# A change to a kernel

A Trainium2 kernel in raw Bass. Each change is traced through the code before it is run; then its result is given, and at the end why.

## The inputs

The reference program's inputs, by name, type and shape:

~~~text
x: float32 [128, 128, 256]
adj: int32 [128, 128, 128]
L0_gnn_weight: float32 [3, 256, 256]
L0_gnn_w_ih: float32 [768, 256]
L0_gnn_w_hh: float32 [768, 256]
L0_gnn_b_ih: float32 [768]
L0_gnn_b_hh: float32 [768]
L1_gnn_W: float32 [256, 256]
L1_gnn_a: float32 [1, 512]
~~~

## The kernel

This version passes the check below. Parts that the changes do not touch are left out, as marked.

~~~python
from contextlib import ExitStack
import concourse.bass as bass
from concourse import mybir
F32 = mybir.dt.float32
F32R = mybir.dt.float32r
F16 = mybir.dt.float16
I32 = mybir.dt.int32
ALU = mybir.AluOpType
ACT = mybir.ActivationFunctionType
AX_X = mybir.AxisListType.X
AX_XY = mybir.AxisListType.XY
AX_XYZ = mybir.AxisListType.XYZ
P = 128
D = 256
KC = D // P
GROUP = 4
T = GROUP * P
LAYERS = 3
GATES = 3 * KC
ALPHA = 0.2
EPS = 1e-5
MASKED = -1e30
HSCALE = 2048.0
NSCALE = 16.0
VSCALE = 16.0
PSCALE = 16384.0
# ... lines 27 to 30 left out
SIDE = {
# ... lines 32 to 72 left out
    (5, 7): [("split_gnn", 1, 1), ("first_transpose", 1, 0, 1), ("first_transpose", 1, 1, 1), ("apply_att", 0, 0)],
    (1, 6): [("scores", 0, -1)],
    (3, 6): [("scores", 1, -1)],
    (4, 1): [("softmax", 1, -1)],
# ... lines 77 to 82 left out
    24: [("neighbours", 0, 0)],
    28: [("neighbours", 0, 1)],
}
HEAD = [("apply_gnn", 1), ("split_gnn", 1), ("first_transpose", 1, 0),
        ("first_transpose", 1, 1)]
# ... lines 88 to 103 stand in the diff
    return p * 4 + 2 * a + c + 1
def per_graph(p, a, b):
    return p * 8 + 4 * a + b + 1
def per_gate(p, a, layer, c):
# ... lines 108 to 113 stand in the diff
    if not (isinstance(count, int) and count < 1):
        engine.wait_ge(semaphore, count)
def graph_blocks(nc, x, adj, weight, w_ih, w_hh, b_ih, b_hh, att_w, att_a, out):
    graphs = x.shape[0]
    pairs = graphs // (2 * GROUP)
    assert x.shape[1:] == (P, D) and weight.shape[0] == LAYERS and graphs == pairs * 2 * GROUP
    ctx = ExitStack()
    with ctx:
        def sb(name, shape, dtype):
            return ctx.enter_context(nc.sbuf_tensor(name, shape, dtype))
        def sem(name):
            return ctx.enter_context(nc.semaphore(name))
        ident = sb("ident", [P, P], F32)
        wi_hi = sb("wi_hi", [P, LAYERS, KC, 3 * D], F16)
# ... lines 128 to 132 left out
        c12 = sb("c12", [P, 2, D], F32)
# ... lines 134 to 140 left out
        down_gate, down_half, down_att = (down[:, i:i + 1] for i in range(3))
        consts = sb("consts", [P, 4, GROUP], F32)
        quarter, per_d, eps, minus_half = (consts[:, i, :] for i in range(4))
        def both(name, shape, dtype):
            return [sb(f"{name}{a}", shape, dtype) for a in range(2)]
# ... lines 146 to 149 left out
        ht = both("ht", [P, KC, T], F32)
# ... lines 151 to 153 left out
        relu_gnn = sb("relu_gnn", [P, GROUP, D], F32)
        def bank(name):
            return ctx.enter_context(nc.psum_tensor(name, [P, 512], F32))
        nb_bank, t_bank = bank("nb_bank"), bank("t_bank")
        KINDS = ("gnn", "att")
        stats = {k: sb(f"stats_{k}", [P, GROUP, 6], F32) for k in KINDS}
        ln_all = {k: sb(f"ln_{k}", [P, 11, GROUP], F32) for k in KINDS}
        ln = {k: [ln_all[k][:, i, :] for i in range(11)] for k in KINDS}
# ... lines 162 to 164 left out
        adj_s_ready, first_h_lo_ready = sem("adj_s_ready"), sem("first_h_lo_ready")
        stats_ready = {k: sem(f"stats_{k}_ready") for k in KINDS}
        ln_step = {k: sem(f"ln_step_{k}") for k in KINDS}
        LN_STEPS = 10
        nb_hi_ready, nb_lo_ready, nb_done, x1_ready = sem("nb_hi_ready"), sem("nb_lo_ready"), sem("nb_done"), sem("x1_ready")
# ... lines 170 to 172 left out
        out_v = out.rearrange("(n b) t d -> n t b d", b=GROUP)
        adj_v = adj.rearrange("(n b) s t -> n s b t", b=GROUP)
        def dram_group(view, index):
            return view[bass.ds(index, 1)].rearrange("n t b d -> (n t) b d")
# ... lines 177 to 219 left out
        def norm_factors(pool, kind, p, a, last_read):
            base = (per_group(p, a) - 1) * LN_STEPS
            st = stats[kind]
            total, gap, m2, gap2, gap2_4, m2_d, var, rstd, scaled, shift, var_eps = ln[kind]
            step = ln_step[kind]
            pool.wait_ge(stats_ready[kind], per_group(p, a))
            wait_reached(pool, last_read, per_group(p, a) - 1)
            nc.gpsimd.tensor_tensor(total, st[:, :, 1], st[:, :, 4], ALU.add).then_inc(step, 1)
            nc.gpsimd.tensor_tensor(gap, st[:, :, 1], st[:, :, 4], ALU.subtract).then_inc(step, 1)
            nc.gpsimd.tensor_tensor(m2, st[:, :, 2], st[:, :, 5], ALU.add).then_inc(step, 1)
            pool.wait_ge(step, base + 2)
            nc.gpsimd.tensor_tensor(scaled, total, minus_half, ALU.mult)
            nc.gpsimd.tensor_tensor(gap2, gap, gap, ALU.mult).then_inc(step, 1)
            pool.wait_ge(step, base + 3)
            nc.gpsimd.tensor_tensor(m2_d, m2, per_d, ALU.mult).then_inc(step, 1)
            pool.wait_ge(step, base + 4)
            nc.gpsimd.tensor_tensor(gap2_4, gap2, quarter, ALU.mult).then_inc(step, 1)
            pool.wait_ge(step, base + 6)
            nc.gpsimd.tensor_tensor(var, gap2_4, m2_d, ALU.add).then_inc(step, 1)
            pool.wait_ge(step, base + 7)
            nc.gpsimd.tensor_tensor(var_eps, var, eps, ALU.add).then_inc(step, 1)
            pool.wait_ge(step, base + 8)
            nc.gpsimd.tensor_tensor(rstd, var_eps, minus_half, ALU.pow).then_inc(step, 1)
            pool.wait_ge(step, base + 9)
            nc.gpsimd.tensor_tensor(shift, scaled, rstd, ALU.mult).then_inc(step, 1)
        def products(bank_ap, terms, start=True, stop=True):
            todo = [m for w_hi, w_lo, d_hi, d_lo in terms for m in ((w_hi, d_hi), (w_hi, d_lo), (w_lo, d_hi))]
            for i, (w, d) in enumerate(todo):
                last = nc.tensor.matmul(bank_ap, w, d, start=start and i == 0,
                                        stop=stop and i == len(todo) - 1)
            return last
# ... lines 251 to 278 left out
        with ExitStack() as setup:
            def tmp(name, shape, dtype=F32):
                return setup.enter_context(nc.sbuf_tensor(name, shape, dtype))
# ... lines 282 to 301 left out
            hi_ready = setup.enter_context(nc.semaphore("hi_ready"))
# ... lines 303 to 340 left out
            with nc.Block() as block:
# ... lines 342 to 432 left out
                def _(dve):
# ... lines 434 to 466 left out
                    def fill(n, *which):
# ... lines 468 to 471 left out
                        hi, lo, scale = split_target(*which)
# ... lines 473 to 494 left out
        x_res = both("x_res", [P, GROUP, D], F32)
        x_out = both("x_out", [P, GROUP, D], F32)
        adj_att = both("adj_att", [P, GROUP, P], I32)
        u_hi = both("u_hi", [P, GROUP, D], F16)
        u_lo = both("u_lo", [P, GROUP, D], F16)
        s12 = both("s12", [P, GROUP, 2], F32)
        row_scale = both("row_scale", [P, GROUP], F32)
        relu_att = sb("relu_att", [P, GROUP, D], F32)
        dot_terms = sb("dot_terms", [P, GROUP, 2, D], F32)
        vt_hi = sb("vt_hi", [P, KC, T], F16)
        vt_lo = sb("vt_lo", [P, KC, T], F16)
        hn_b = [sb(f"hn_b{c}", [P, T], F32) for c in range(2)]
# ... lines 507 to 511 left out
        score = sb("score", [P, GROUP, P], F32)
        prob = sb("prob", [P, GROUP, P], F32)
        prob_s = sb("prob_s", [P, 2, GROUP, P], F16)
        pt_s = sb("pt_s", [P, 2, GROUP, P], F16)
        row_max = sb("row_max", [P, GROUP], F32)
        minus_max = sb("minus_max", [P, GROUP], F32)
        row_sum = sb("row_sum", [P, GROUP], F32)
        row_inv = sb("row_inv", [P, GROUP], F32)
        row_live = sb("row_live", [P, GROUP], F32)
        hn_bank, r_bank, in_bank, z_bank = bank("hn_bank"), bank("r_bank"), bank("in_bank"), bank("z_bank")
# ... lines 522 to 533 stand in the diff
        hn_done, r_done, in_done = sem("hn_done"), sem("r_done"), sem("in_done")
        res_t_done = sem("res_t_done")
        gather_done, s2_done, attend_done = sem("gather_done"), sem("s2_done"), sem("attend_done")
        pt_landed = [sem(f"pt_landed{a}") for a in range(2)]
        hn_ready, tanh_r_ready, n_ready, tanh_z_ready = (sem("hn_ready"), sem("tanh_r_ready"), sem("n_ready"),
                                                         sem("tanh_z_ready"))
        ht_hi_ready = sem("ht_hi_ready")
        relu_att_ready = sem("relu_att_ready")
        u_hi_ready, vt_hi_ready, prob_ready, prob_hi_ready = (sem("u_hi_ready"), sem("vt_hi_ready"),
                                                               sem("prob_ready"), sem("prob_hi_ready"))
        rn_ready, n_pre_ready, diff_ready, zdiff_ready, h_ready = (sem("rn_ready"), sem("n_pre_ready"),
                                                                   sem("diff_ready"), sem("zdiff_ready"),
                                                                   sem("h_ready"))
        ht_lo_ready = sem("ht_lo_ready")
        u_lo_ready, vt_lo_ready, prob_lo_ready = sem("u_lo_ready"), sem("vt_lo_ready"), sem("prob_lo_ready")
        dots_ready = sem("dots_ready")
        mask_ready, sum_ready, leaky_ready, masked_ready, max_ready, minus_max_ready = (
            sem("mask_ready"), sem("sum_ready"), sem("leaky_ready"), sem("masked_ready"), sem("max_ready"),
            sem("minus_max_ready"))
        inv_ready, row_scale_ready, out_ready = sem("inv_ready"), sem("row_scale_ready"), sem("out_ready")
# ... lines 554 to 561 left out
        def all_pairs(engine, gate, side):
# ... lines 563 to 566 left out
            with engine.Fori(1, pairs - 1) as p:
                slots(p, gate, side)
            slots(pairs - 1, gate, side)
            for stage, *which in TAIL:
                if stage in side:
                    side[stage](pairs - 1, *which)
        with nc.Block() as block:
            @block.sync
            def _(sp):
                def store(p, a):
# ... lines 577 to 582 stand in the diff
                    sp.dma_start(x_res[a][:], dram_group(x_v, index)).then_inc(x_res_loaded[a], 16)
                    wait_reached(sp, mask_ready, per_group(p - 1, a))
                    sp.dma_start(adj_att[a][:], dram_group(adj_v, index)).then_inc(adj_att_loaded[a], 16)
                def transpose(p, a, layer, c):
                    sp.wait_ge(ht_lo_ready, per_later_layer(p, a, layer, c))
                    sp.sem_inc(sp_step, 1)
                    sp.dma_start_transpose(h_s[a][:, c].rearrange("p s b t -> p (s b) t"),
                                           ht_s[layer % 2][a][:, c].rearrange("p s t -> p (s t)")).then_inc(
                                               h_landed[layer - 1][a][c], 16)
                def probs_transpose(p, a):
                    sp.wait_ge(prob_lo_ready, per_group(p, a))
                    sp.sem_inc(sp_step, 1)
                    wait_reached(sp, gather_done, per_chunk(p, a, 0) - 1)
                    sp.sem_inc(sp_step, 1)
                    sp.dma_start_transpose(pt_s[:].rearrange("p s b t -> p (s b) t"),
# ... lines 598 to 607 stand in the diff
                    n = per_gate(p, a, layer, c)
                    row = {"hn": 4, "r": 0, "in": 4, "z": 2}[name] + c
                    cols = slice(row * P, (row + 1) * P)
                    from_h = [(wh_hi[:, k, cols], wh_lo[:, k, cols], ht_s[layer % 2][a][:, k, 0, :],
# ... lines 612 to 614 left out
                    if name == "hn":
                        if c == 0 and layer == 0:
                            for k in range(KC):
                                pe.wait_ge(first_ht_landed[a][k], per_load(p))
                        elif c == 0:
                            pe.wait_ge(ht_lo_ready, per_later_layer(p, a, layer, 1))
                        wait_reached(pe, hn_ready, n - 1)
                        products(hn_bank[:], from_h).then_inc(hn_done, 1)
                    elif name == "r":
                        wait_reached(pe, tanh_r_ready, n - 1)
                        products(r_bank[:], from_h, stop=False)
                        if c == 0:
                            pe.wait_ge(nb_lo_ready, per_gate(p, a, layer, 1))
                        products(r_bank[:], from_nb, start=False).then_inc(r_done, 1)
                    elif name == "in":
                        wait_reached(pe, n_pre_ready, n - 1)
                        products(in_bank[:], from_nb).then_inc(in_done, 1)
                    else:
                        wait_reached(pe, tanh_z_ready, n - 1)
                        products(z_bank[:], from_h + from_nb).then_inc(z_done, 1)
                def columns_of(source, b):
# ... lines 636 to 698 stand in the diff
                    n = per_gate(p, a, layer, c)
                    if name == "hn":
                        act.wait_ge(hn_done, n)
                        wait_reached(act, rn_ready, n - 2)
                        nc.scalar.activation(hn_b[c][:], hn_bank[:], ACT.Identity,
                                             bias=b_hn[:, c:c + 1], scale=down_gate).then_inc(hn_ready, 1)
                    elif name == "r":
                        act.wait_ge(r_done, n)
                        wait_reached(act, rn_ready, n - 2)
                        nc.scalar.activation(tanh_r[c][:], r_bank[:], ACT.Tanh, bias=b_rz[:, c:c + 1],
                                             scale=down_half).then_inc(tanh_r_ready, 1)
                    elif name == "z":
                        act.wait_ge(n_pre_ready, n)
                        wait_reached(act, h_ready, n - 2)
                        nc.scalar.activation(n_out[c][:], n_pre[c][:], ACT.Tanh,
                                             bias=bih[:, 4 + c:5 + c]).then_inc(n_ready, 1)
                        act.wait_ge(z_done, n)
                        wait_reached(act, zdiff_ready, n - 2)
                        nc.scalar.activation(tanh_z[c][:], z_bank[:], ACT.Tanh, bias=b_rz[:, 2 + c:3 + c],
                                             scale=down_half).then_inc(tanh_z_ready, 1)
# ... lines 719 to 722 left out
                def apply_att(p, a):
# ... lines 724 to 727 left out
                def split_att(p, a):
                    wait_reached(act, gather_done, per_chunk(p, 0, 0) - 1)
                    act.wait_ge(relu_att_ready, per_group(p, a))
                    nc.scalar.activation(u_hi[a][:], relu_att[:], ACT.Copy, scale=HSCALE).then_inc(u_hi_ready, 1)
                def softmax(p, a):
                    act.wait_ge(minus_max_ready, per_group(p, a))
                    for b in range(GROUP):
                        last = nc.scalar.activation(prob[:, b, :], score[:, b, :], ACT.Exp,
                                                    bias=minus_max[:, b:b + 1], accum_out=row_sum[:, b:b + 1])
                    last.then_inc(prob_ready, 1)
                def split_probs(p, a):
                    act.wait_ge(prob_ready, per_group(p, a))
                    if a == 1:
                        act.wait_ge(pt_landed[0], per_load(p))
# ... lines 742 to 758 stand in the diff
                    n = per_gate(p, a, layer, c)
                    if name == "r":
                        dve.wait_ge(hn_ready, n)
                        dve.wait_ge(tanh_r_ready, n)
                        wait_reached(dve, n_ready, n - 2)
                        nc.vector.scalar_tensor_tensor(n_pre[c][:], tanh_r[c][:], 1.0, hn_b[c][:], ALU.add,
                                                       ALU.mult).then_inc(rn_ready, 1)
                    elif name == "in":
                        dve.wait_ge(rn_ready, n)
                        dve.wait_ge(in_done, n)
                        nc.vector.scalar_tensor_tensor(n_pre[c][:], in_bank[:], down_gate, n_pre[c][:], ALU.mult,
                                                       ALU.add).then_inc(n_pre_ready, 1)
                def update(p, a, layer, c):
                    n = per_gate(p, a, layer, c)
                    dve.wait_ge(n_ready, n)
                    wait_reached(dve, h_ready, n - 2)
                    if layer == 0:
                        dve.wait_ge(ht_ready, per_chunk(p, a, c))
                    nc.vector.scalar_tensor_tensor(diff[c][:], ht[a][:, c, :], 1.0 / HSCALE if layer == 0 else 1.0,
                                                   n_out[c][:], ALU.mult, ALU.subtract).then_inc(diff_ready, 1)
                    dve.wait_ge(diff_ready, n)
                    dve.wait_ge(tanh_z_ready, n)
                    nc.vector.scalar_tensor_tensor(diff[c][:], tanh_z[c][:], 1.0, diff[c][:], ALU.add,
                                                   ALU.mult).then_inc(zdiff_ready, 1)
                    dve.wait_ge(zdiff_ready, n)
                    nc.vector.scalar_tensor_tensor(ht[a][:, c, :], diff[c][:], 0.5, n_out[c][:], ALU.mult,
                                                   ALU.add).then_inc(h_ready, 1)
                def split_state(p, a, layer, c):
                    q = layer % 2
                    dve.wait_ge(ht_hi_ready, per_later_layer(p, a, layer, c))
                    nc.vector.scalar_tensor_tensor(ht_s[q][a][:, c, 1, :], ht[a][:, c, :], HSCALE, ht_s[q][a][:, c, 0, :],
# ... lines 790 to 802 stand in the diff
                    wait_reached(dve, gather_done, per_chunk(p, 0, 0) - 1)
                    nc.vector.scalar_tensor_tensor(u_lo[a][:], relu_att[:], HSCALE, u_hi[a][:], ALU.mult,
                                                   ALU.subtract).then_inc(u_lo_ready, 1)
                def dots(p, a, half):
                    for b in (2 * half, 2 * half + 1):
                        for i in range(2):
                            last = nc.vector.tensor_tensor_reduce(dot_terms[:, b, i, :], relu_att[:, b, :],
                                                                  c12[:, i, :], 1.0, 0.0, ALU.mult, ALU.add,
                                                                  s12[a][:, b, i:i + 1])
                    if half == 1:
                        last.then_inc(dots_ready, 1)
                def scores(p, a):
                    n = per_group(p, a)
                    dve.wait_ge(adj_att_loaded[a], per_load(p))
                    wait_reached(dve, prob_lo_ready, n - 1)
                    nc.vector.tensor_scalar(prob[:], adj_att[a][:], 0.0, MASKED, ALU.is_equal,
# ... lines 819 to 825 stand in the diff
                    nc.vector.scalar_tensor_tensor(score[:], score[:], ALPHA, score[:], ALU.mult,
                                                   ALU.max).then_inc(leaky_ready, 1)
                    dve.wait_ge(leaky_ready, n)
                    dve.wait_ge(mask_ready, n)
                    nc.vector.tensor_tensor(score[:], score[:], prob[:], ALU.add).then_inc(masked_ready, 1)
                    dve.wait_ge(masked_ready, n)
                    nc.vector.tensor_reduce(row_max[:], score[:], AX_X, ALU.max).then_inc(max_ready, 1)
                    dve.wait_ge(max_ready, n)
                    nc.vector.tensor_scalar(minus_max[:], row_max[:], -1.0, None, ALU.mult).then_inc(minus_max_ready, 1)
                def split_probs(p, a):
                    n = per_group(p, a)
                    dve.wait_ge(prob_ready, n)
                    nc.vector.tensor_scalar(row_live[:], row_max[:], 0.5 * MASKED, down_att, ALU.is_gt, ALU.mult)
                    nc.vector.reciprocal(row_inv[:], row_sum[:]).then_inc(inv_ready, 1)
                    dve.wait_ge(inv_ready, n)
                    nc.vector.tensor_tensor(row_scale[a][:], row_live[:], row_inv[:],
                                            ALU.mult).then_inc(row_scale_ready, 1)
# ... lines 843 to 872 stand in the diff
                    pool.wait_ge(first_ht_landed[a][c], per_load(p))
# ... lines 874 to 885 stand in the diff
    import numpy as _np
    import concourse.bacc as _bacc
    from concourse import mybir as _mybir
    from concourse.bass_utils import run_bass_kernel_spmd as _run
# ... lines 890 to 899 left out
~~~

## The check

Each version is built for the chip and then run in the instruction-level simulator with its race detector on. The run must end, and the outputs must be finite and agree with the reference within bounds. A version can fail by a data race, a semaphore race, a deadlock, NaN or inf, wrong values, a read of memory that it has not written, or a refusal by the build. The simulator fills memory that was never written with NaN and refuses most reads of bytes that still belong to an earlier tile.

## Change 1, to the kernel above

~~~diff
--- before.py
+++ after.py
@@ -88,16 +88,22 @@
 LAST_SLOT_SIDE = {
     (5, 0): [("residual", 0, 0, 0), ("update", 0, 2, 1, 0)],
     (5, 1): [("gather", 1, 1, -1), ("attend", 1, 0, -1)],
-    (5, 2): [("residual", 0, 1, 0), ("stats_att", 0, 0)],
+    (5, 2): [("residual", 0, 1, 0), ("stats_att", 0, 0), ("tail_norm", 0, 0)],
     (5, 3): [("attend", 1, 1, -1), ("load_att", 1, 0), ("store", 1, -1)],
-    (5, 4): [("update", 1, 2, 0, 0), ("apply_att", 0, 0)],
-    (5, 5): [("split_att", 0, 0)],
+    (5, 4): [("update", 1, 2, 0, 0), ("tail_apply", 0, 0), ("tail_u_hi", 0, 0), ("tail_dots", 0, 0, 0)],
+    (5, 5): [("tail_mask", 0, 0)],
+    (5, 6): [("tail_dots", 0, 1, 0)],
 }
-TAIL = [("update", 1, 2, 1), ("residual", 1, 0), ("residual", 1, 1), ("stats_att", 1), ("dots", 0, 0),
-        ("dots", 0, 1), ("scores", 0), ("apply_att", 1), ("split_att", 1), ("softmax", 0), ("dots", 1, 0),
-        ("dots", 1, 1), ("split_probs", 0), ("probs_transpose", 0), ("scores", 1), ("gather", 0, 0), ("gather", 0, 1),
-        ("softmax", 1), ("attend", 0, 0), ("split_probs", 1), ("probs_transpose", 1), ("attend", 0, 1), ("store", 0), ("gather", 1, 0),
-        ("gather", 1, 1), ("attend", 1, 0), ("attend", 1, 1), ("store", 1)]
+TAIL = [("update", 1, 2, 1), ("residual", 1, 0), ("tail_row", 0, 0), ("tail_row", 0, 1), ("residual", 1, 1),
+        ("stats_att", 1), ("tail_norm", 1), ("tail_mask", 1), ("tail_apply", 1), ("tail_u_hi", 1),
+        ("tail_scores", 0, 0), ("tail_softmax", 0, 0), ("tail_dots", 1, 0), ("tail_row", 1, 0), ("tail_dots", 1, 1),
+        ("tail_row", 1, 1), ("tail_probs", 0, 0), ("tail_pt_hi", 0, 0), ("tail_scores", 0, 1), ("tail_softmax", 0, 1),
+        ("tail_scores", 1, 0), ("tail_softmax", 1, 0), ("tail_pt_lo", 0, 0), ("tail_probs", 0, 1), ("tail_pt_hi", 0, 1),
+        ("tail_scores", 1, 1), ("tail_softmax", 1, 1), ("tail_u_lo", 0), ("tail_pt_lo", 0, 1), ("tail_probs", 1, 0),
+        ("tail_pt_hi", 1, 0), ("tail_gather", 0, 0), ("tail_pt_lo", 1, 0), ("tail_gather", 0, 1), ("tail_probs", 1, 1),
+        ("tail_pt_hi", 1, 1), ("tail_u_lo", 1), ("tail_scale", 0), ("tail_attend", 0, 0), ("tail_pt_lo", 1, 1),
+        ("tail_attend", 0, 1), ("tail_gather", 1, 0), ("tail_gather", 1, 1), ("tail_scale", 1), ("tail_store", 0, 0),
+        ("tail_store", 0, 1), ("tail_attend", 1, 0), ("tail_attend", 1, 1), ("tail_store", 1, 0), ("tail_store", 1, 1)]
 def per_group(p, a):
     return p * 2 + a + 1
 def per_chunk(p, a, c):
@@ -108,6 +114,8 @@
     return p * 12 + 4 * layer + 2 * a + c + 1
 def per_later_layer(p, a, layer, c):
     return p * 8 + 4 * (layer - 1) + 2 * a + c + 1
+def per_half(a, half):
+    return 2 * a + half + 1
 def per_load(p):
     return p * 16 + 16
 def wait_reached(engine, semaphore, count):
@@ -522,12 +530,30 @@
         w_bank, s_bank = bank("w_bank"), bank("s_bank")
         def after_gates(p):
             return isinstance(p, int) and p == pairs - 1
-        def scores_bank(p, a):
-            return (s_bank, hn_bank)[a] if after_gates(p) else t_bank
-        def gather_bank(p, half):
-            return (s_bank, r_bank if after_gates(p) else w_bank)[half]
-        def attend_bank(p, half):
-            return (z_bank, nb_bank)[half] if after_gates(p) else (s_bank, w_bank)[half]
+        def residual_bank(p, a, c):
+            return in_bank if after_gates(p) and a == 1 and c == 1 else t_bank
+        attention_banks = (s_bank, w_bank)
+        tail_row_banks = (s_bank, hn_bank)
+        tail_prob_banks = ((r_bank, t_bank), (z_bank, nb_bank))
+        tail_gather_banks = ((s_bank, w_bank), (hn_bank, in_bank))
+        tail_attend_banks = ((r_bank, t_bank), (s_bank, w_bank))
+        tail_relu = (relu_att, relu_gnn)
+        tail_score = (score, hn_b[0][:].rearrange("p (b t) -> p b t", b=GROUP))
+        tail_prob = (prob, hn_b[1][:].rearrange("p (b t) -> p b t", b=GROUP))
+        tail_pt = (pt_s, prob_s)
+        tail_max, tail_neg, tail_sum, tail_inv, tail_live = (both(f"tail_{what}", [P, GROUP], F32) for what in
+                                                             ("max", "neg", "sum", "inv", "live"))
+        tail_relu_ready, tail_dots_ready, tail_mask_ready = (sem("tail_relu_ready"), sem("tail_dots_ready"),
+                                                             sem("tail_mask_ready"))
+        tail_norm_step, tail_norm_ready, tail_row_done = (sem("tail_norm_step"), sem("tail_norm_ready"),
+                                                          sem("tail_row_done"))
+        tail_masked_ready, tail_sum_ready, tail_leaky_ready = (sem("tail_masked_ready"), sem("tail_sum_ready"),
+                                                               sem("tail_leaky_ready"))
+        tail_max_ready, tail_neg_ready, tail_prob_ready = (sem("tail_max_ready"), sem("tail_neg_ready"),
+                                                           sem("tail_prob_ready"))
+        tail_var_ready, tail_rstd_ready = sem("tail_var_ready"), sem("tail_rstd_ready")
+        tail_turned, tail_pt_hi_ready, tail_pt_lo_ready, tail_inv_ready = (
+            sem("tail_turned"), sem("tail_pt_hi_ready"), sem("tail_pt_lo_ready"), sem("tail_inv_ready"))
         x_res_loaded = [sem(f"x_res_loaded{a}") for a in range(2)]
         adj_att_loaded = [sem(f"adj_att_loaded{a}") for a in range(2)]
         out_stored = [sem(f"out_stored{a}") for a in range(2)]
@@ -577,6 +603,11 @@
                     index = sp.snap(p * 2 + a)
                     sp.wait_ge(out_ready, per_chunk(p, a, 1))
                     sp.dma_start(dram_group(out_v, index), x_out[a][:]).then_inc(out_stored[a], 16)
+                def tail_store(p, a, half):
+                    sp.wait_ge(out_ready, per_chunk(p, a, half))
+                    graphs = slice(2 * half, 2 * half + 2)
+                    sp.dma_start(dram_group(out_v, 2 * p + a)[:, graphs, :], x_out[a][:, graphs, :]).then_inc(
+                        out_stored[a], 16)
                 def load_att(p, a):
                     index = sp.snap(p * 2 + a)
                     wait_reached(sp, out_ready, per_chunk(p - 1, a, 1))
@@ -598,10 +629,11 @@
                                            prob_s[:].rearrange("p s b t -> p (s b t)")).then_inc(pt_landed[a], 16)
                 all_pairs(sp, lambda *step: None, {
                     "load_gnn": lambda p, a: load_gnn(sp, p, a), "store": store, "load_att": load_att,
+                    "tail_store": tail_store,
                     "probs_transpose": probs_transpose,
                     "transpose": transpose, "first_transpose": lambda *which: first_transpose_sp(sp, *which)})
                 for a in range(2):
-                    sp.wait_ge(out_stored[a], per_load(pairs - 1))
+                    sp.wait_ge(out_stored[a], per_load(pairs - 2) + 32)
             @block.tensor
             def _(pe):
                 def gate(p, a, layer, name, c):
@@ -636,63 +668,89 @@
                     return source[:, b * P:(b + 1) * P]
                 def residual(p, a, c):
                     pe.wait_ge(h_ready, per_gate(p, a, LAYERS - 1, c))
-                    wait_reached(pe, x1_ready, per_chunk(p, a, c) - 1)
+                    if not (after_gates(p) and a == 1 and c == 1):
+                        wait_reached(pe, x1_ready, per_chunk(p, a, c) - 1)
                     if a == 0 and c == 0:
                         wait_reached(pe, sum_ready, per_group(p - 1, 1))
+                    if after_gates(p) and a == 1 and c == 1:
+                        pe.wait_ge(n_pre_ready, per_gate(p, 1, LAYERS - 1, 1))
                     for b in range(GROUP):
-                        last = nc.tensor.transpose(t_bank[:, b * P:(b + 1) * P], ht[a][:, c, b * P:(b + 1) * P], ident[:])
+                        last = nc.tensor.transpose(residual_bank(p, a, c)[:, b * P:(b + 1) * P],
+                                                   ht[a][:, c, b * P:(b + 1) * P], ident[:])
                     last.then_inc(res_t_done, 1)
                 def scores(p, a):
                     pe.wait_ge(dots_ready, per_group(p, a))
-                    if after_gates(p) and a == 1:
-                        pe.wait_ge(hn_ready, per_gate(p, 1, LAYERS - 1, 1))
-                    elif after_gates(p):
-                        pe.wait_ge(out_ready, per_chunk(p - 1, 1, 0))
-                    elif a == 1:
+                    if a == 1:
                         pe.wait_ge(sum_ready, per_group(p, 0))
                     else:
                         pe.wait_ge(x1_ready, per_chunk(p, 1, 1))
                     for b in range(GROUP):
-                        last = nc.tensor.transpose(scores_bank(p, a)[:, b * P:(b + 1) * P],
+                        last = nc.tensor.transpose(t_bank[:, b * P:(b + 1) * P],
                                                    s12[a][:, b, 1:2].broadcast_to([P, P]), ident[:])
                     last.then_inc(s2_done, 1)
-                def gather(p, a, half):
-                    n = per_chunk(p, a, half)
-                    pe.wait_ge(u_lo_ready, per_group(p, a))
-                    pe.wait_ge(pt_landed[a], per_load(p))
-                    if after_gates(p) and half == 1:
-                        pe.wait_ge(tanh_r_ready, per_gate(p, 1, LAYERS - 1, 1))
-                        if a == 1:
-                            pe.wait_ge(vt_lo_ready, n - 2)
-                    elif not after_gates(p):
-                        wait_reached(pe, out_ready, n - 2 + (half == 0))
-                    else:
-                        pe.wait_ge(sum_ready, per_group(p, a))
+                def gather_products(banks, pt, a, half):
                     for k in range(KC):
                         for i in range(2):
                             b = 2 * half + i
-                            target = gather_bank(p, half)[:, (2 * k + i) * P:(2 * k + i + 1) * P]
+                            target = banks[half][:, (2 * k + i) * P:(2 * k + i + 1) * P]
                             cols = slice(k * P, (k + 1) * P)
                             last = products(target, [(u_hi[a][:, b, cols], u_lo[a][:, b, cols],
-                                                      pt_s[:, 0, b, :], pt_s[:, 1, b, :])])
-                    last.then_inc(gather_done, 1)
-                def attend(p, a, half):
-                    n = per_chunk(p, a, half)
-                    pe.wait_ge(vt_lo_ready, n)
-                    if after_gates(p) and a == 0:
-                        pe.wait_ge(tanh_z_ready, per_gate(p, 1, LAYERS - 1, 1))
-                        pe.wait_ge(nb_lo_ready, per_gate(p, 1, LAYERS - 1, 1))
-                    elif after_gates(p):
-                        pe.wait_ge(out_ready, n - 2)
+                                                      pt[:, 0, b, :], pt[:, 1, b, :])])
+                    return last
+                def gather(p, a, half):
+                    pe.wait_ge(u_lo_ready, per_group(p, a))
+                    pe.wait_ge(pt_landed[a], per_load(p))
+                    wait_reached(pe, out_ready, per_chunk(p, a, 0) - 1)
+                    gather_products(attention_banks, pt_s, a, half).then_inc(gather_done, 1)
+                def attend_products(banks, half):
                     for i in range(2):
                         nodes = slice((2 * half + i) * P, (2 * half + i + 1) * P)
-                        last = products(attend_bank(p, half)[:, i * D:(i + 1) * D],
+                        last = products(banks[half][:, i * D:(i + 1) * D],
                                         [(vt_hi[:, k, nodes], vt_lo[:, k, nodes], wa_hi[:, k, :], wa_lo[:, k, :])
                                          for k in range(KC)])
-                    last.then_inc(attend_done, 1)
+                    return last
+                def attend(p, a, half):
+                    pe.wait_ge(vt_lo_ready, per_chunk(p, a, half))
+                    attend_products(attention_banks, half).then_inc(attend_done, 1)
+                def tail_row(p, a, half):
+                    pe.wait_ge(tail_dots_ready, per_half(a, half))
+                    if a == 0:
+                        pe.wait_ge(out_ready, per_chunk(p - 1, 1, 0))
+                    else:
+                        pe.wait_ge(hn_ready, per_gate(p, 1, LAYERS - 1, 1))
+                    for b in (2 * half, 2 * half + 1):
+                        last = nc.tensor.transpose(tail_row_banks[a][:, b * P:(b + 1) * P],
+                                                   s12[a][:, b, 1:2].broadcast_to([P, P]), ident[:])
+                    last.then_inc(tail_row_done, 1)
+                def tail_probs(p, a, half):
+                    pe.wait_ge(tail_prob_ready, per_half(a, half))
+                    if half == 0:
+                        pe.wait_ge(tanh_z_ready if a else tanh_r_ready, per_gate(p, 1, LAYERS - 1, 1))
+                    elif a == 0:
+                        pe.wait_ge(x1_ready, per_chunk(p, 1, 0))
+                    else:
+                        pe.wait_ge(nb_lo_ready, per_gate(p, 1, LAYERS - 1, 1))
+                    for b in (2 * half, 2 * half + 1):
+                        last = nc.tensor.transpose(tail_prob_banks[a][half][:, b * P:(b + 1) * P], tail_prob[a][:, b, :],
+                                                   ident[:])
+                    last.then_inc(tail_turned, 1)
+                def tail_gather(p, a, half):
+                    pe.wait_ge(u_lo_ready, per_group(p, a))
+                    pe.wait_ge(tail_pt_lo_ready, per_half(a, half))
+                    if half == 0:
+                        pe.wait_ge(tail_sum_ready, per_half(a, 1))
+                    elif a == 0:
+                        pe.wait_ge(out_ready, per_chunk(p - 1, 1, 1))
+                    else:
+                        pe.wait_ge(x1_ready, per_chunk(p, 1, 1))
+                    gather_products(tail_gather_banks[a], tail_pt[a], a, half).then_inc(gather_done, 1)
+                def tail_attend(p, a, half):
+                    pe.wait_ge(vt_lo_ready, per_chunk(p, a, half))
+                    attend_products(tail_attend_banks[a], half).then_inc(attend_done, 1)
                 all_pairs(pe, gate, {
                     "residual": residual, "neighbours": lambda *which: neighbours_pe(pe, *which), "gather": gather,
-                    "scores": scores, "attend": attend})
+                    "scores": scores, "attend": attend, "tail_row": tail_row, "tail_probs": tail_probs,
+                    "tail_gather": tail_gather, "tail_attend": tail_attend})
             @block.scalar
             def _(act):
                 def gate(p, a, layer, name, c):
@@ -742,17 +800,52 @@
                     else:
                         wait_reached(act, pt_landed[1], per_load(p - 1))
                     nc.scalar.activation(prob_s[:, 0], prob[:], ACT.Copy, scale=PSCALE).then_inc(prob_hi_ready, 1)
-                def gather(p, a, half):
+                def evict_gather(banks, p, a, half):
                     act.wait_ge(gather_done, per_chunk(p, a, half))
                     wait_reached(act, attend_done, per_chunk(p, a, 0) - 1)
                     nc.scalar.activation(vt_hi[:, :, 2 * P * half:2 * P * (half + 1)],
-                                         gather_bank(p, half)[:].rearrange("p (k t) -> p k t", k=KC), ACT.Copy,
+                                         banks[half][:].rearrange("p (k t) -> p k t", k=KC), ACT.Copy,
                                          scale=VSCALE / (HSCALE * PSCALE)).then_inc(vt_hi_ready, 1)
+                def gather(p, a, half):
+                    evict_gather(attention_banks, p, a, half)
+                def tail_gather(p, a, half):
+                    evict_gather(tail_gather_banks[a], p, a, half)
+                def tail_apply(p, a):
+                    act.wait_ge(tail_norm_ready, a + 1)
+                    if a == 0:
+                        act.wait_ge(u_lo_ready, per_group(p, 0) - 1)
+                        act.wait_ge(dots_ready, per_group(p, 0) - 1)
+                    else:
+                        act.wait_ge(first_h_lo_ready, per_group(p, 1))
+                    rstd, shift = ln["att"][7], ln["att"][9]
+                    for b in range(GROUP):
+                        last = nc.scalar.activation(tail_relu[a][:, b, :], x_res[a][:, b, :], ACT.Relu,
+                                                    bias=shift[:, b:b + 1], scale=rstd[:, b:b + 1])
+                        if b % 2 == 1:
+                            last.then_inc(tail_relu_ready, 1)
+                def tail_u_hi(p, a):
+                    act.wait_ge(gather_done, per_chunk(p, 0, 0) - 1)
+                    act.wait_ge(tail_relu_ready, per_half(a, 1))
+                    nc.scalar.activation(u_hi[a][:], tail_relu[a][:], ACT.Copy, scale=HSCALE).then_inc(u_hi_ready, 1)
+                def tail_softmax(p, a, half):
+                    act.wait_ge(tail_neg_ready, per_half(a, half))
+                    for b in (2 * half, 2 * half + 1):
+                        last = nc.scalar.activation(tail_prob[a][:, b, :], tail_score[a][:, b, :], ACT.Exp,
+                                                    bias=tail_neg[a][:, b:b + 1], accum_out=tail_sum[a][:, b:b + 1])
+                    last.then_inc(tail_prob_ready, 1)
+                def tail_pt_hi(p, a, half):
+                    act.wait_ge(tail_turned, per_half(a, half))
+                    act.wait_ge(gather_done, per_chunk(p, 0, 0) - 1)
+                    graphs = slice(2 * half, 2 * half + 2)
+                    nc.scalar.activation(tail_pt[a][:, 0, graphs, :],
+                                         tail_prob_banks[a][half][:].rearrange("p (b t) -> p b t", b=GROUP)[:, graphs, :],
+                                         ACT.Copy, scale=PSCALE).then_inc(tail_pt_hi_ready, 1)
                 all_pairs(act, gate, {
                     "apply_gnn": lambda p, a: apply_gnn(act, p, a), "apply_att": apply_att, "split_state": split_state,
                     "neighbours": lambda *which: neighbours_act(act, *which), "split_att": split_att,
                     "gather": gather, "softmax": softmax,
-                    "split_probs": split_probs})
+                    "split_probs": split_probs, "tail_gather": tail_gather, "tail_apply": tail_apply,
+                    "tail_u_hi": tail_u_hi, "tail_softmax": tail_softmax, "tail_pt_hi": tail_pt_hi})
             @block.vector
             def _(dve):
                 def gate(p, a, layer, name, c):
@@ -790,13 +883,16 @@
                                                    ALU.mult, ALU.subtract).then_inc(ht_lo_ready, 1)
                 def stats_att(p, a):
                     dve.wait_ge(x1_ready, per_chunk(p, a, 1))
-                    wait_reached(dve, ln_step["att"], (per_group(p, a) - 1) * LN_STEPS)
+                    if after_gates(p) and a == 1:
+                        dve.wait_ge(tail_norm_ready, 1)
+                    else:
+                        wait_reached(dve, ln_step["att"], (per_group(p, a) - 1) * LN_STEPS)
                     statistics("att", x_res[a])
                 def residual(p, a, c):
                     dve.wait_ge(x_res_loaded[a], per_load(p))
                     dve.wait_ge(res_t_done, per_chunk(p, a, c))
                     part = x_res[a][:, :, c * P:(c + 1) * P]
-                    nc.vector.tensor_tensor(part, part, t_bank[:].rearrange("p (b t) -> p b t", b=GROUP),
+                    nc.vector.tensor_tensor(part, part, residual_bank(p, a, c)[:].rearrange("p (b t) -> p b t", b=GROUP),
                                             ALU.add).then_inc(x1_ready, 1)
                 def split_att(p, a):
                     dve.wait_ge(u_hi_ready, per_group(p, a))
@@ -819,7 +915,7 @@
                                             ALU.mult).then_inc(mask_ready, 1)
                     dve.wait_ge(s2_done, n)
                     wait_reached(dve, prob_ready, n - 1)
-                    nc.vector.tensor_tensor(score[:], scores_bank(p, a)[:].rearrange("p (b t) -> p b t", b=GROUP),
+                    nc.vector.tensor_tensor(score[:], t_bank[:].rearrange("p (b t) -> p b t", b=GROUP),
                                             s12[a][:, :, 0:1].broadcast_to([P, GROUP, P]),
                                             ALU.add).then_inc(sum_ready, 1)
                     dve.wait_ge(sum_ready, n)
@@ -843,30 +939,119 @@
                     dve.wait_ge(prob_hi_ready, n)
                     nc.vector.scalar_tensor_tensor(prob_s[:, 1], prob[:], PSCALE, prob_s[:, 0], ALU.mult,
                                                    ALU.subtract).then_inc(prob_lo_ready, 1)
-                def gather(p, a, half):
+                def evict_gather(banks, p, a, half):
                     dve.wait_ge(vt_hi_ready, per_chunk(p, a, half))
                     part = slice(2 * P * half, 2 * P * (half + 1))
                     nc.vector.scalar_tensor_tensor(vt_lo[:, :, part],
-                                                   gather_bank(p, half)[:].rearrange("p (k t) -> p k t", k=KC),
+                                                   banks[half][:].rearrange("p (k t) -> p k t", k=KC),
                                                    VSCALE / (HSCALE * PSCALE), vt_hi[:, :, part],
                                                    ALU.mult, ALU.subtract).then_inc(vt_lo_ready, 1)
-                def attend(p, a, half):
+                def finish(banks, p, a, half):
                     dve.wait_ge(attend_done, per_chunk(p, a, half))
                     dve.wait_ge(row_scale_ready, per_group(p, a))
                     wait_reached(dve, out_stored[a], per_load(p - 1))
                     for i in range(2):
                         b = 2 * half + i
                         last = nc.vector.scalar_tensor_tensor(
-                            x_out[a][:, b, :], attend_bank(p, half)[:, i * D:(i + 1) * D],
+                            x_out[a][:, b, :], banks[half][:, i * D:(i + 1) * D],
                             row_scale[a][:, b:b + 1], x_res[a][:, b, :], ALU.mult, ALU.add)
                     last.then_inc(out_ready, 1)
+                def gather(p, a, half):
+                    evict_gather(attention_banks, p, a, half)
+                def attend(p, a, half):
+                    finish(attention_banks, p, a, half)
+                def tail_gather(p, a, half):
+                    evict_gather(tail_gather_banks[a], p, a, half)
+                def tail_attend(p, a, half):
+                    finish(tail_attend_banks[a], p, a, half)
+                def tail_norm(p, a):
+                    base = 5 * a
+                    st = stats["att"]
+                    total, gap, m2, gap2_4, m2_d, var_eps = (ln["att"][i] for i in (0, 1, 2, 4, 5, 10))
+                    rstd, shift = ln["att"][7], ln["att"][9]
+                    dve.wait_ge(stats_ready["att"], per_group(p, a))
+                    if a == 0:
+                        dve.wait_ge(relu_att_ready, per_group(p, 0) - 1)
+                    else:
+                        dve.wait_ge(tail_relu_ready, per_half(0, 1))
+                    nc.vector.tensor_tensor(gap, st[:, :, 1], st[:, :, 4], ALU.subtract).then_inc(tail_norm_step, 1)
+                    nc.vector.tensor_tensor(m2, st[:, :, 2], st[:, :, 5], ALU.add).then_inc(tail_norm_step, 1)
+                    dve.wait_ge(tail_norm_step, base + 1)
+                    nc.vector.scalar_tensor_tensor(gap2_4, gap, 0.25, gap, ALU.mult, ALU.mult).then_inc(tail_norm_step, 1)
+                    dve.wait_ge(tail_norm_step, base + 2)
+                    nc.vector.tensor_scalar(m2_d, m2, 1.0 / D, EPS, ALU.mult, ALU.add).then_inc(tail_norm_step, 1)
+                    dve.wait_ge(tail_norm_step, base + 4)
+                    nc.vector.tensor_tensor(var_eps, gap2_4, m2_d, ALU.add).then_inc(tail_var_ready, 1)
+                    nc.vector.tensor_tensor(total, st[:, :, 1], st[:, :, 4], ALU.add).then_inc(tail_norm_step, 1)
+                    dve.wait_ge(tail_norm_step, base + 5)
+                    dve.wait_ge(tail_rstd_ready, a + 1)
+                    nc.vector.scalar_tensor_tensor(shift, total, -0.5, rstd, ALU.mult, ALU.mult).then_inc(tail_norm_ready, 1)
+                def tail_dots(p, a, half):
+                    dve.wait_ge(tail_relu_ready, per_half(a, half))
+                    for b in (2 * half, 2 * half + 1):
+                        for i in range(2):
+                            last = nc.vector.tensor_tensor_reduce(dot_terms[:, b, i, :], tail_relu[a][:, b, :],
+                                                                  c12[:, i, :], 1.0, 0.0, ALU.mult, ALU.add,
+                                                                  s12[a][:, b, i:i + 1])
+                    last.then_inc(tail_dots_ready, 1)
+                def tail_mask(p, a):
+                    dve.wait_ge(adj_att_loaded[a], per_load(p))
+                    if a == 0:
+                        dve.wait_ge(prob_lo_ready, per_group(p, 0) - 1)
+                    else:
+                        dve.wait_ge(rn_ready, per_gate(p, 1, LAYERS - 1, 1))
+                    nc.vector.tensor_scalar(tail_prob[a][:], adj_att[a][:], 0.0, MASKED, ALU.is_equal,
+                                            ALU.mult).then_inc(tail_mask_ready, 1)
+                def tail_scores(p, a, half):
+                    n = per_half(a, half)
+                    graphs = slice(2 * half, 2 * half + 2)
+                    mask, e = tail_prob[a][:, graphs, :], tail_score[a][:, graphs, :]
+                    dve.wait_ge(tail_mask_ready, a + 1)
+                    dve.wait_ge(tail_dots_ready, n)
+                    nc.vector.tensor_tensor(mask, mask, s12[a][:, graphs, 0:1].broadcast_to([P, 2, P]),
+                                            ALU.add).then_inc(tail_masked_ready, 1)
+                    dve.wait_ge(tail_masked_ready, n)
+                    dve.wait_ge(tail_row_done, per_half(a, 1))
+                    if a == 0:
+                        dve.wait_ge(prob_ready, per_group(p, 0) - 1)
+                    nc.vector.tensor_tensor(e, tail_row_banks[a][:].rearrange("p (b t) -> p b t", b=GROUP)[:, graphs, :],
+                                            mask, ALU.add).then_inc(tail_sum_ready, 1)
+                    dve.wait_ge(tail_sum_ready, n)
+                    nc.vector.scalar_tensor_tensor(e, e, ALPHA, e, ALU.mult, ALU.max).then_inc(tail_leaky_ready, 1)
+                    dve.wait_ge(tail_leaky_ready, n)
+                    nc.vector.tensor_reduce(tail_max[a][:, graphs], e, AX_X, ALU.max).then_inc(tail_max_ready, 1)
+                    dve.wait_ge(tail_max_ready, n)
+                    nc.vector.tensor_scalar(tail_neg[a][:, graphs], tail_max[a][:, graphs], -1.0, None,
+                                            ALU.mult).then_inc(tail_neg_ready, 1)
+                def tail_pt_lo(p, a, half):
+                    graphs = slice(2 * half, 2 * half + 2)
+                    dve.wait_ge(tail_pt_hi_ready, per_half(a, half))
+                    nc.vector.scalar_tensor_tensor(
+                        tail_pt[a][:, 1, graphs, :],
+                        tail_prob_banks[a][half][:].rearrange("p (b t) -> p b t", b=GROUP)[:, graphs, :], PSCALE,
+                        tail_pt[a][:, 0, graphs, :], ALU.mult, ALU.subtract).then_inc(tail_pt_lo_ready, 1)
+                def tail_u_lo(p, a):
+                    dve.wait_ge(u_hi_ready, per_group(p, a))
+                    nc.vector.scalar_tensor_tensor(u_lo[a][:], tail_relu[a][:], HSCALE, u_hi[a][:], ALU.mult,
+                                                   ALU.subtract).then_inc(u_lo_ready, 1)
+                def tail_scale(p, a):
+                    dve.wait_ge(tail_prob_ready, per_half(a, 1))
+                    nc.vector.tensor_scalar(tail_live[a][:], tail_max[a][:], 0.5 * ALPHA * MASKED, down_att, ALU.is_gt,
+                                            ALU.mult)
+                    nc.vector.reciprocal(tail_inv[a][:], tail_sum[a][:]).then_inc(tail_inv_ready, 1)
+                    dve.wait_ge(tail_inv_ready, a + 1)
+                    nc.vector.tensor_tensor(row_scale[a][:], tail_live[a][:], tail_inv[a][:],
+                                            ALU.mult).then_inc(row_scale_ready, 1)
                 all_pairs(dve, gate, {
                     "stats_gnn": lambda p, a: stats_gnn(dve, p, a), "split_gnn": lambda p, a: split_gnn(dve, p, a),
                     "stats_att": stats_att,
                     "update": update, "split_state": split_state,
                     "residual": residual, "split_att": split_att, "dots": dots,
                     "neighbours": lambda *which: neighbours_dve(dve, *which), "gather": gather, "scores": scores,
-                    "split_probs": split_probs, "attend": attend})
+                    "split_probs": split_probs, "attend": attend, "tail_norm": tail_norm, "tail_dots": tail_dots,
+                    "tail_mask": tail_mask, "tail_scores": tail_scores, "tail_pt_lo": tail_pt_lo,
+                    "tail_u_lo": tail_u_lo, "tail_scale": tail_scale, "tail_gather": tail_gather,
+                    "tail_attend": tail_attend})
             @block.gpsimd
             def _(pool):
                 def whole_state(p, a, c):
@@ -874,12 +1059,16 @@
                     wait_reached(pool, res_t_done, per_chunk(p - 1, a, c))
                     nc.gpsimd.tensor_tensor(ht[a][:, c, :], ht_s[0][a][:, c, 0, :], ht_s[0][a][:, c, 1, :],
                                             ALU.add).then_inc(ht_ready, 1)
+                def tail_norm(p, a):
+                    pool.wait_ge(tail_var_ready, a + 1)
+                    nc.gpsimd.tensor_tensor(ln["att"][7], ln["att"][10], minus_half, ALU.pow).then_inc(tail_rstd_ready, 1)
                 whole_state(0, 0, 0)
                 whole_state(0, 0, 1)
                 all_pairs(pool, lambda *step: None, {
                     "first_transpose": whole_state,
                     "stats_gnn": lambda p, a: norm_factors(pool, "gnn", p, a, relu_gnn_ready),
-                    "stats_att": lambda p, a: norm_factors(pool, "att", p, a, relu_att_ready)})
+                    "stats_att": lambda p, a: after_gates(p) or norm_factors(pool, "att", p, a, relu_att_ready),
+                    "tail_norm": tail_norm})
 _INS = ["x", "adj", "L0_gnn_weight", "L0_gnn_w_ih", "L0_gnn_w_hh", "L0_gnn_b_ih", "L0_gnn_b_hh", "L1_gnn_W",
         "L1_gnn_a"]
 def kernel(**inputs):
~~~

### Trace

1. Hunks in order.
 - LAST_SLOT_SIDE and TAIL: the last pair gets its own tail_* stages.
 - `per_half(a, half)`: counts 1 to 4.
 - Banks: fixed banks for ordinary pairs, tail tables for the last pair. The aliases are `tail_relu`=(relu_att, relu_gnn), `tail_score`=(score, hn_b[0]), `tail_prob`=(prob, hn_b[1]) and `tail_pt`=(pt_s, prob_s). Ten [P, 4] F32 tiles and 17 semaphores are new.
 - SP: half stores and a new final wait count.
 - PE: residual(1,1) goes to in_bank; tail_row, tail_probs, tail_gather and tail_attend are added.
 - ACT: tail_apply, tail_u_hi, tail_softmax, tail_pt_hi, tail_gather.
 - DVE: tail_norm, tail_dots, tail_mask, tail_scores, tail_pt_lo, tail_u_lo, tail_scale, and the evictions.
 - Pool: only the pow for the last pair; `norm_factors` is skipped there.

2. Ordinary gather wait. The old half 0 wait is n-1 and the old half 1 wait is n-2. With n = per_chunk(p,a,half), both equal `per_chunk(p, a, 0) - 1`. Pair 0, a=0 gives 0 and is skipped; pair 1, a=0 gives 4. The count is unchanged.

3. Stores. Before the tail, out_stored[a] holds 16(pairs-1). Two half stores add 32, giving 16·pairs+16. `per_load(pairs - 2) + 32` = 16(pairs-2)+16+32, the same. Can a half store's increments satisfy the DVE wait `per_load(p - 1)` = 16(pairs-1) early? `tail_store(p,a,0)` is issued only after out_ready for half 0, and DVE passed that wait before producing it. The half 1 wait is already met. Half 1 writes other graphs of x_out than the ones being stored, so there is no overlap.

4. Layer norm, a=0. DVE increments tail_norm_step for gap(1), m2(2), gap2_4(3), m2_d(4), total(5). The waits 1, 2, 4, 5 cover gap, m2, both addends and total; a=1 uses base 5. Pool waits tail_var_ready a+1, writes slot 7, and DVE waits tail_rstd_ready a+1 before shift. Slots 7 and 9 for a=1 overwrite what ACT reads for a=0, but DVE first waits `tail_relu_ready` ≥ per_half(0,1)=2, and Pool follows DVE's var_eps. Stats for a=1 wait tail_norm_ready 1, after every read of st. Prior Pool work on slots is covered by relu_att_ready per_group(p,0)-1. The arithmetic gives gap²/4 + m2/D + EPS and -total·rstd/2, both right.

5. Does Pool's `after_gates(p) or norm_factors(...)` skip wrong pairs? Inside Fori p is not an int, and offset -1 yields pairs-2; only pairs-1 is skipped. Nothing printed in the tail waits on the missing ln_step increments, since stats_att(1) changed its wait.

6. Aliased SBUF.
 - relu_att: ACT waits the earlier u_lo_ready and dots_ready. relu_gnn: ACT waits first_h_lo_ready per_group(p,1); its producer is left out.
 - hn_b[1]: tail_mask(1) waits rn_ready for the last gate, the last reader. hn_b[0] is written by the same DVE later still.
 - prob: tail_mask(0) waits the previous prob_lo_ready. score: waits the previous prob_ready.
 - prob_s: did the last DMA transpose finish reading? tail_pt_hi waits gather_done per_chunk(p,0,0)-1, and PE's gather for pair pairs-2, a=1 waited pt_landed[1]. It did, and pt_s is free by the same count.
 - u_hi and u_lo: the same gather_done wait, passed on through u_hi_ready.

7. PSUM banks. The Trainium skill's PSUM page says two engines on one bank and quadrant collide even at disjoint columns, so half-bank use matters.
 - tail_row(a,0) and (a,1) share one bank; DVE waits tail_row_done per_half(a,1), after both. s_bank is free by out_ready per_chunk(p-1,1,0); hn_bank by hn_ready.
 - tail_probs puts each half in its own bank. r_bank: tanh_r_ready. t_bank: x1_ready for residual(1,0), the last t_bank residual. z_bank: tanh_z_ready. nb_bank: nb_lo_ready.
 - ACT's pt_hi read precedes DVE's pt_lo read through tail_pt_hi_ready.
 - residual(1,1) into in_bank waits n_pre_ready of the last gate.
 - tail_gather(0): s_bank after tail_sum_ready 2, w_bank after out_ready per_chunk(p-1,1,1). tail_gather(1): hn_bank after tail_sum_ready 4, in_bank after x1_ready per_chunk(p,1,1).
 - tail_attend(0,h) into r_bank/t_bank follows tail_pt_lo_ready h+1, already waited by PE in tail_gather. tail_attend(1,h) into s_bank/w_bank follows vt_lo_ready of a=1, beyond the a=0 evictions.

8. vt buffers. Eviction for a=1 waits attend_done per_chunk(p,1,0)-1, which is attend(0,1). PE issues attend(0,1) before gather(1,0), so the count is reachable.

9. Deadlock test by queue.
 - DVE (5,4) waits the ACT apply of that slot, which needs tail_norm from (5,2); update there needs n_ready of an earlier gate. Closed.
 - PE: residual(1,0), rows(0), residual(1,1), rows(1), probs(0,0), probs(0,1), probs(1,0), gather(0,0), gather(0,1), probs(1,1), attend(0,*), gather(1,*).
 - ACT: softmax(0,0), pt_hi(0,0), softmax(0,1), softmax(1,0), pt_hi(0,1), softmax(1,1), pt_hi(1,0), gather(0,*), pt_hi(1,1).
 - DVE: scores(0,0), dots(1,*), scores(0,1), scores(1,0), pt_lo(0,0), scores(1,1), u_lo(0), pt_lo(0,1), gather(0,0), pt_lo(1,0), gather(0,1), u_lo(1), scale(0), attend(0,0), pt_lo(1,1).
 Each DVE wait on ACT needs an ACT item standing behind DVE items already issued: pt_lo(0,0) needs pt_hi(0,0), which needs only scores(0,0). softmax(1,1) needs scores(1,1), behind pt_lo(0,0). No cycle. Every semaphore's counts follow the order (0,0),(0,1),(1,0),(1,1).

10. Values. A masked entry reaches about -1e30, and leaky max makes it -2e29. The live threshold is 0.5·0.2·(-1e30) = -1e29, so a fully masked row gets scale 0 and others stay live. PE's transpose of each 128×128 fp32 block fills pt[:,0/1,b,:] in the layout gather reads. tail_live precedes the reciprocal, whose completion is waited on the in-order DVE queue.

11. Legality and space. The pow on GpSimd takes SBUF operands only. PSUM is read by ACT and DVE and written by PE in fp32. Ten tiles of 16 bytes are small. The scheduler of slots is partly left out; the (5,6) key has the same form as the others.

12. Forecast: every alias and bank reuse has a closing wait. The riskiest new access is tail_pt_hi's write to prob_s, closed by `act.wait_ge(gather_done, per_chunk(p, 0, 0) - 1)` through PE's pt_landed wait. A pass is expected, with the remaining doubt in the left-out lines.

Verdict before the run: it passes the check (chance of passing: 85 in 100).

### Result

The version passed the check. It also gave the right result on a Trainium2 chip.

## Why change 1 passed

A near version failed with a data race:

~~~text
PsumBankConflict: PSUM bank conflict (core 0): DVE READ(hn_bank) and the earlier PE WRITE(hn_bank) both use PSUM bank 2, partitions 0-31, and nothing orders them: the earlier instruction is PE instruction #10392 and engine DVE is only synchronized with PE instructions through #10390.
Prior Instruction I-3082 :  PE Matmult out=[dt.float32@hn_bank_set+384:[[512, 128], [1, 128]]] in=[dt.float32@ident_set:[[128, 128], [1, 128]], dt.float32@s121_set+7:[[8, 128], [0, 128]]] start_tensor_calc=True stop_tensor_calc=True is_transpose=True tile_size=(128, 128) tile_position=(0, 0)  update:S[tail_row_done]++1
[cut]
~~~

From that version to this one (the hunks that bear on the fault; 3 others are left out):

~~~diff
--- before.py
+++ after.py
@@ -535,7 +535,7 @@
         attention_banks = (s_bank, w_bank)
         tail_row_banks = (s_bank, hn_bank)
-        tail_prob_banks = (r_bank, t_bank)
+        tail_prob_banks = ((r_bank, t_bank), (z_bank, nb_bank))
         tail_gather_banks = ((s_bank, w_bank), (hn_bank, in_bank))
-        tail_attend_banks = ((z_bank, nb_bank), (s_bank, w_bank))
+        tail_attend_banks = ((r_bank, t_bank), (s_bank, w_bank))
         tail_relu = (relu_att, relu_gnn)
         tail_score = (score, hn_b[0][:].rearrange("p (b t) -> p b t", b=GROUP))
@@ -725,10 +725,12 @@
                 def tail_probs(p, a, half):
                     pe.wait_ge(tail_prob_ready, per_half(a, half))
-                    if a == 0:
-                        pe.wait_ge(tanh_r_ready, per_gate(p, 1, LAYERS - 1, 1))
+                    if half == 0:
+                        pe.wait_ge(tanh_z_ready if a else tanh_r_ready, per_gate(p, 1, LAYERS - 1, 1))
+                    elif a == 0:
+                        pe.wait_ge(x1_ready, per_chunk(p, 1, 0))
                     else:
-                        pe.wait_ge(x1_ready, per_chunk(p, 1, 0))
+                        pe.wait_ge(nb_lo_ready, per_gate(p, 1, LAYERS - 1, 1))
                     for b in (2 * half, 2 * half + 1):
-                        last = nc.tensor.transpose(tail_prob_banks[a][:, b * P:(b + 1) * P], tail_prob[a][:, b, :],
+                        last = nc.tensor.transpose(tail_prob_banks[a][half][:, b * P:(b + 1) * P], tail_prob[a][:, b, :],
                                                    ident[:])
                     last.then_inc(tail_turned, 1)
@@ -1014,5 +1012,5 @@
                                             ALU.add).then_inc(tail_masked_ready, 1)
                     dve.wait_ge(tail_masked_ready, n)
-                    dve.wait_ge(tail_row_done, n)
+                    dve.wait_ge(tail_row_done, per_half(a, 1))
                     if a == 0:
                         dve.wait_ge(prob_ready, per_group(p, 0) - 1)
~~~

The easiest place to break is the score row. `tail_row(a, 0)` and `tail_row(a, 1)` write different columns of one bank, `tail_row_banks[a]`, and `tail_scores` reads that bank one half at a time. `dve.wait_ge(tail_row_done, per_half(a, 1))` makes even the half 0 read wait for both writes: count 2 for a=0 and 4 for a=1.

The near version had `dve.wait_ge(tail_row_done, n)`. For `tail_scores(1, 0)`, n is 3. The message names a DVE read of `hn_bank` and a PE write at `+384`, which is graph 3 of half 1. DVE was ordered only through PE #10390, while that write is #10392. The read is therefore likely that of `tail_scores(1, 0)`.

The message gives the rule as bank and partitions. The Trainium skill's PSUM page agrees: two engines on one bank and quadrant collide even at disjoint columns.

The same diff removes the same sharing for probabilities. `((r_bank, t_bank), (z_bank, nb_bank))` gives each half its own bank, so PE can turn half 1 while ACT and DVE read half 0. `tail_probs` waits for each bank's last reader: `tanh_r_ready`, `x1_ready`, `tanh_z_ready` or `nb_lo_ready`. A version with only that hazard was not run.

The trace in hindsight. Step 7 decided it: it asked about half-bank use, found the wait on `per_half(a, 1)`, and noted the separate probability banks.

Step 1 is false in "17 semaphores": the printed `sem("tail_...")` calls number 18. Step 9 is false in "which needs only scores(0,0)". `tail_pt_hi(0,0)` needs `tail_probs(0,0)`, which stands on PE behind `tail_row(1,1)`, and that waits for `tail_dots_ready` 4. DVE issues `tail_dots(1,1)` before `tail_pt_lo(0,0)`, so there is still no cycle.

The `first_h_lo_ready` cover for `relu_gnn` and the slot scheduler rested on left-out lines. The simulator's pass found no race or deadlock there in the checked run; the chip run shows a right result.

To carry over. When a stage on PSUM is split into halves so that one engine reads a half while TensorE writes the other, check that the halves lie in different banks or quadrants, or that the reads and writes of the shared bank are ordered, as here, where the first read waits for the last write to the bank.
